# Slot counts for the per-group tiles in a software-pipelined GNN-then-GAT kernel with a hand-ordered tensor engine

A Trainium2 kernel in Tile, reviewed for correctness before it was run.

## The reference

~~~python
import numpy as np
import jax
import jax.numpy as jnp
def _softmax(x, axis=-1):
    return jax.nn.softmax(x, axis=axis)
def _gelu(x):
    return jax.nn.gelu(x, approximate=True)
def _silu(x):
    return jax.nn.silu(x)
def _sigmoid(x):
    return jax.nn.sigmoid(x)
def _layernorm(x, axis=-1, eps=1e-5):
    m = jnp.mean(x, axis=axis, keepdims=True)
    v = jnp.var(x, axis=axis, keepdims=True)
    return (x - m) / jnp.sqrt(v + eps)
def _scatter_add(tgt, idx, src, axis=0):
    return tgt.at[idx].add(src)
def _segment_sum(src, seg, n):
    return jax.ops.segment_sum(src, seg, n)
kernel_name = 'mk_adj_preln_d2_adj_256_6af9d3'
def setup_inputs(seed: int = 0):
    np.random.seed(seed)
    _w = jnp.asarray
    def _rec_inputs():
        import jax
        import jax.numpy as jnp
        _gk = jax.random.key(seed)
        x = -0.0002928 + 1 * jax.random.normal(jax.random.fold_in(_gk, 1), (128, 128, 256), jnp.float32)
        _a = jax.random.bernoulli(jax.random.fold_in(_gk, 2), 0.03125, (128, 128, 128))
        _a = jnp.logical_or(_a, jnp.swapaxes(_a, -1, -2))
        _a = jnp.logical_or(_a, jnp.eye(128, dtype=bool))
        _af = _a.astype(jnp.float32)
        _af = _af * jax.random.uniform(jax.random.fold_in(_gk, 3), (128, 128, 128), jnp.float32, 0.05, 1)
        adj = _af
        return x, adj
    x, adj = _rec_inputs()
    def _L0_gnn_setup():
        import jax, jax.numpy as jnp
        import numpy as np
        key = jax.random.key(seed)
        k1, k2, k3, k4 = jax.random.split(key, 4)
        B, N, F_in, F_out = (8, 2048, 256, 256)
        x = jax.random.normal(k1, (B, N, F_in), dtype=jnp.float32)
        adj = jax.random.uniform(k2, (B, N, N), dtype=jnp.float32)
        stdv = 1.0 / np.sqrt(F_out)
        weight = jax.random.uniform(k3, (F_in, F_out), dtype=jnp.float32, minval=-stdv, maxval=stdv)
        bias = jax.random.uniform(k4, (F_out,), dtype=jnp.float32, minval=-stdv, maxval=stdv)
        return {'x': x, 'adj': adj, 'weight': weight, 'bias': bias}
    _L0_gnn_all = _L0_gnn_setup()
    _L0_gnn_in = {k: v for k, v in _L0_gnn_all.items() if k in ('weight', 'bias', )}
    del _L0_gnn_all
    def _L1_gnn_setup():
        import jax, jax.numpy as jnp
        import numpy as np
        DIM = 256
        HEADS = 8
        BS = 8
        N = 1024
        NEG = -1000000000.0
        key = jax.random.key(seed)
        ks = jax.random.split(key, 8)
        feats = jax.random.normal(ks[0], (BS, N, DIM), dtype=jnp.float32)
        adj_mat = (jax.random.uniform(ks[1], (BS, N, N)) < 0.1).astype(jnp.float32)
        s = 1.0 / np.sqrt(DIM)
        fc_w = jax.random.normal(ks[2], (DIM, DIM * HEADS), dtype=jnp.float32) * s
        fc_b = jnp.zeros((DIM * HEADS,), dtype=jnp.float32)
        q_w = jax.random.normal(ks[3], (DIM, 1), dtype=jnp.float32) * s
        q_b = jnp.zeros((1,), dtype=jnp.float32)
        k_w = jax.random.normal(ks[4], (DIM, 1), dtype=jnp.float32) * s
        k_b = jnp.zeros((1,), dtype=jnp.float32)
        fp_w = jax.random.normal(ks[5], (DIM * HEADS, DIM), dtype=jnp.float32) * (1.0 / np.sqrt(DIM * HEADS))
        fp_b = jnp.zeros((DIM,), dtype=jnp.float32)
        return {'feats': feats, 'adj_mat': adj_mat, 'fc_w': fc_w, 'fc_b': fc_b, 'q_w': q_w, 'q_b': q_b, 'k_w': k_w, 'k_b': k_b, 'fp_w': fp_w, 'fp_b': fp_b}
    _L1_gnn_all = _L1_gnn_setup()
    _L1_gnn_in = {k: v for k, v in _L1_gnn_all.items() if k in ('fc_w', 'fc_b', 'q_w', 'q_b', 'k_w', 'k_b', 'fp_w', 'fp_b', )}
    del _L1_gnn_all
    return {
        "x": x,
        "adj": adj,
        "L0_gnn_weight": _L0_gnn_in["weight"],
        "L0_gnn_bias": _L0_gnn_in["bias"],
        "L1_gnn_fc_w": _L1_gnn_in["fc_w"],
        "L1_gnn_fc_b": _L1_gnn_in["fc_b"],
        "L1_gnn_q_w": _L1_gnn_in["q_w"],
        "L1_gnn_q_b": _L1_gnn_in["q_b"],
        "L1_gnn_k_w": _L1_gnn_in["k_w"],
        "L1_gnn_k_b": _L1_gnn_in["k_b"],
        "L1_gnn_fp_w": _L1_gnn_in["fp_w"],
        "L1_gnn_fp_b": _L1_gnn_in["fp_b"],
    }
def reference(x, adj, L0_gnn_weight, L0_gnn_bias, L1_gnn_fc_w, L1_gnn_fc_b, L1_gnn_q_w, L1_gnn_q_b, L1_gnn_k_w, L1_gnn_k_b, L1_gnn_fp_w, L1_gnn_fp_b):
    import jax
    import jax.numpy as jnp
    def _L0_gnn_ref(x, adj, weight, bias):
        import jax, jax.numpy as jnp
        import numpy as np
        support = jnp.einsum('bni,io->bno', x, weight)
        out = jnp.einsum('bnm,bmo->bno', adj, support)
        return out + bias
    def _L1_gnn_ref(feats, adj_mat, fc_w, fc_b, q_w, q_b, k_w, k_b, fp_w, fp_b):
        import jax, jax.numpy as jnp
        import numpy as np
        DIM = 256
        HEADS = 8
        BS = 8
        N = 1024
        NEG = -1000000000.0
        bs, n, dim = feats.shape
        feat_proj = (feats @ fc_w + fc_b).reshape(bs, n, HEADS, dim).transpose(0, 2, 1, 3)
        q = feat_proj @ q_w + q_b
        k = feat_proj @ k_w + k_b
        logits = q + jnp.swapaxes(k, -1, -2)
        masked = logits + (1.0 - adj_mat[:, None]) * NEG
        masked = jax.nn.leaky_relu(masked, negative_slope=0.01)
        attn = jax.nn.softmax(masked, axis=-1)
        out = attn @ feat_proj
        out = out.transpose(0, 2, 1, 3).reshape(bs, n, HEADS * dim)
        out = out @ fp_w + fp_b + feats
        return jax.nn.sigmoid(out)
    h = jnp.maximum(_layernorm(x, axis=-1), 0.0)
    x = x + _L0_gnn_ref(h, adj, L0_gnn_weight, L0_gnn_bias)
    h = jnp.maximum(_layernorm(x, axis=-1), 0.0)
    x = x + _L1_gnn_ref(h, adj, L1_gnn_fc_w, L1_gnn_fc_b, L1_gnn_q_w, L1_gnn_q_b, L1_gnn_k_w, L1_gnn_k_b, L1_gnn_fp_w, L1_gnn_fp_b)
    return x
_drawn_inputs = setup_inputs
def setup_inputs(seed=0):
    import zlib
    import numpy as np
    out = dict(_drawn_inputs(seed))
    spreads = {'L1_gnn_fc_b': (0.0, 0.661), 'L1_gnn_fp_b': (0.0, 0.646)}
    factors = {'L0_gnn_bias': 2.747}
    for name, (base, spread) in spreads.items():
        noise = np.random.default_rng([zlib.crc32(name.encode()), seed]).standard_normal(out[name].shape)
        drawn = base * np.exp(spread * noise) if base else spread * noise
        out[name] = jnp.asarray(drawn.astype(out[name].dtype))
    for name, factor in factors.items():
        out[name] = (out[name] * factor).astype(out[name].dtype)
    return out
~~~

## The kernel before

This version deadlocked:

~~~text
DeadlockException: Deadlock detected!
Tile xg_1850 (needed by I-1851, InstDMACopy from kernel.py::65) is waiting for a slot of tag 'xg' (without tag= or offset=, a tile's tag is its name) of pool 'io' (bufs=2); all of that tag's slots are held by xg_1388, xg_926.
Tile x1_1042 (needed by I-1048, InstTensorTensor from kernel.py::224) is waiting for a slot of tag 'x1' (without tag= or offset=, a tile's tag is its name) of pool 'group' (bufs=2); all of that tag's slots are held by x1_447, x1_609.
Tile ag_2314 (needed by I-2315, InstDMACopy from kernel.py::67) is waiting for a slot of tag 'ag' (without tag= or offset=, a tile's tag is its name) of pool 'io' (bufs=2); all of that tag's slots are held by ag_1390, ag_1852.
Tile mask_1884 (needed by I-1885, InstTensorScalarPtr from kernel.py::194) is waiting for a slot of tag 'mask' (without tag= or offset=, a tile's tag is its name) of pool 'group' (bufs=2); all of that tag's slots are held by mask_1422, mask_960.
If the tiles on a line above must be live at the same time, raise bufs= for their tag or give some of them another tag.
  line 467, in kernel: with _tile.TileContext(nc) as tc:
~~~

~~~python
from contextlib import ExitStack
import concourse.bass as bass
import concourse.tile as tile
from concourse import mybir
from concourse.bass import ts
from concourse.masks import make_identity
from concourse._compat import with_exitstack
FP = mybir.dt.float32
AF = mybir.ActivationFunctionType
ALU = mybir.AluOpType
AX = mybir.AxisListType
PSUM = bass.MemoryType.PSUM
P = 128
D = 256
NC = D // P
H = 8
HD = H * D
GB = 4
Q = 32
NB = P // Q
NEG = -1000000000.0
EPS = 1e-5
@with_exitstack
def gnn_then_gat_kernel(
    ctx: ExitStack,
    tc: tile.TileContext,
    x: bass.AP,
    adj: bass.AP,
    w0: bass.AP,
    b0: bass.AP,
    fc_w: bass.AP,
    fc_b: bass.AP,
    q_w: bass.AP,
    q_b: bass.AP,
    k_w: bass.AP,
    k_b: bass.AP,
    fp_w: bass.AP,
    fp_b: bass.AP,
    out: bass.AP,
):
    nc = tc.nc
    NG = x.shape[0] // GB
    const = ctx.enter_context(tc.tile_pool(name="const", bufs=1))
    io = ctx.enter_context(tc.tile_pool(name="io", bufs=2))
    ident = const.tile([P, P], FP, name="ident")
    make_identity(nc, ident)
    eps = const.tile([P, 1], FP, name="eps")
    nc.vector.memset(eps, EPS)
    w0_sb = const.tile([P, NC, D], FP, name="w0_sb")
    nc.sync.dma_start(w0_sb, w0.rearrange("(c p) o -> p c o", p=P))
    b0_bc = const.tile([P, D], FP, name="b0_bc")
    nc.sync.dma_start(b0_bc, b0.partition_broadcast(P))
    fpb_bc = const.tile([P, D], FP, name="fpb_bc")
    nc.sync.dma_start(fpb_bc, fp_b.partition_broadcast(P))
    wt = [const.tile([P, H, P], FP, name=f"wt{m}") for m in range(7)]
    wqk = const.tile([P, NC, Q], FP, name="wqk")
    nc.vector.memset(wqk, 0.0)
    mq = const.tile([P, 1], FP, name="mq")
    mk = const.tile([P, 1], FP, name="mk")
    lb = const.tile([P, 1], FP, name="lb")
    rb = const.tile([P, 1], FP, name="rb")
    heads = const.tile([P, H], FP, name="heads")
    def load(g):
        xg = io.tile([P, GB, D], FP, name="xg", tag="xg")
        nc.sync.dma_start(xg, x[ts(g, GB)].rearrange("b n d -> n b d"))
        ag = io.tile([P, GB, P], FP, name="ag", tag="ag")
        nc.sync.dma_start(ag, adj[ts(g, GB)].rearrange("b n m -> n b m"))
        return xg, ag
    with tc.tile_pool(name="setup", bufs=1) as sp, tc.tile_pool(
        name="setup_ps", bufs=2, space=PSUM
    ) as spp:
        NK = HD // P
        fcw = sp.tile([P, NC, HD], FP, name="fcw")
        nc.sync.dma_start(fcw, fc_w.rearrange("(c p) e -> p c e", p=P))
        fpq = sp.tile([P, NK, D + 2], FP, name="fpq")
        nc.sync.dma_start(fpq[:, :, 0:D], fp_w.rearrange("(k p) o -> p k o", p=P))
        qk_col = sp.tile([P, NC, 2], FP, name="qk_col")
        nc.sync.dma_start(qk_col[:, :, 0:1], q_w.rearrange("(c p) o -> p c o", p=P))
        nc.sync.dma_start(qk_col[:, :, 1:2], k_w.rearrange("(c p) o -> p c o", p=P))
        fcb = sp.tile([NK, P], FP, name="fcb")
        nc.sync.dma_start(fcb, fc_b.rearrange("(k p) -> k p", p=P))
        qkb = sp.tile([P, 2], FP, name="qkb")
        nc.sync.dma_start(qkb[:, 0:1], q_b.partition_broadcast(P))
        nc.sync.dma_start(qkb[:, 1:2], k_b.partition_broadcast(P))
        for k in range(NK):
            nc.gpsimd.tensor_copy(fpq[:, k, D : D + 2], qk_col[:, k % NC, :])
        fcwT = sp.tile([P, NK, D], FP, name="fcwT")
        b12 = sp.tile([P, H, P], FP, name="b12")
        for k2 in range(NK // 2):
            tp = spp.tile([P, 2, NC, P], FP, name="tp", tag="tp")
            for kk in range(2):
                for c in range(NC):
                    nc.tensor.transpose(tp[:, kk, c, :], fcw[:, c, ts(2 * k2 + kk, P)], ident)
            nc.vector.tensor_copy(
                fcwT[:, ts(k2, 2), :], tp.rearrange("p k c d -> p k (c d)")
            )
        for h in range(H):
            for c in range(NC):
                mp = spp.tile([P, D + 2], FP, name="mp", tag="mp")
                for kk in range(NC):
                    nc.tensor.matmul(
                        mp,
                        lhsT=fcwT[:, NC * h + kk, ts(c, P)],
                        rhs=fpq[:, NC * h + kk, :],
                        start=(kk == 0),
                        stop=(kk == NC - 1),
                    )
                nc.scalar.copy((wt[0], wt[1])[c][:, h, :], mp[:, 0:P])
                nc.scalar.copy((b12, wt[2])[c][:, h, :], mp[:, P:D])
                nc.vector.tensor_copy(wqk[:, c, h : h + 1], mp[:, D : D + 1])
                nc.vector.tensor_copy(wqk[:, c, H + h : H + h + 1], mp[:, D + 1 : D + 2])
        nc.vector.tensor_tensor(wt[4], b12, wt[0], ALU.subtract)
        nc.vector.tensor_tensor(wt[6], wt[2], b12, ALU.subtract)
        nc.vector.tensor_tensor(wt[5], wt[2], wt[4], ALU.subtract)
        nc.vector.tensor_tensor(wt[3], wt[1], wt[5], ALU.subtract)
        fcbT_ps = spp.tile([P, NK], FP, name="fcbT_ps", tag="tp")
        nc.tensor.transpose(fcbT_ps, fcb, ident[0:NK, 0:NK])
        fcbT = sp.tile([P, NK], FP, name="fcbT")
        nc.vector.tensor_copy(fcbT, fcbT_ps)
        fcb_bc = sp.tile([P, NK, P], FP, name="fcb_bc")
        nc.vector.tensor_copy(fcb_bc, fcbT.unsqueeze(2).to_broadcast([P, NK, P]))
        bqk = sp.tile([P, 2 * H], FP, name="bqk")
        bp = spp.tile([P, D], FP, name="bp", tag="mp")
        for k in range(NK):
            nc.tensor.matmul(
                bp, lhsT=fcb_bc[:, k, :], rhs=fpq[:, k, 0:D], start=(k == 0), stop=(k == NK - 1)
            )
        nc.vector.tensor_tensor(fpb_bc, bp, fpb_bc, ALU.add)
        qp = spp.tile([P, H, 2], FP, name="qp", tag="tp")
        for h in range(H):
            for kk in range(NC):
                nc.tensor.matmul(
                    qp[:, h, :],
                    lhsT=fcb_bc[:, NC * h + kk, :],
                    rhs=qk_col[:, kk, :],
                    start=(kk == 0),
                    stop=(kk == NC - 1),
                )
        nc.vector.tensor_tensor(
            bqk.rearrange("p (two h) -> p two h", two=2),
            qp.rearrange("p h two -> p two h"),
            qkb.unsqueeze(2).to_broadcast([P, 2, H]),
            ALU.add,
        )
        rows = sp.tile([P, Q], FP, name="rows")
        nc.vector.tensor_reduce(
            rows, ident.rearrange("p (g r) -> p r g", r=Q), AX.X, ALU.add
        )
        nc.vector.tensor_reduce(mq, rows[:, 0:H], AX.X, ALU.add)
        nc.vector.tensor_reduce(mk, rows[:, H : 2 * H], AX.X, ALU.add)
        nc.vector.tensor_tensor(heads, rows[:, 0:H], rows[:, H : 2 * H], ALU.add)
        sel = sp.tile([P, 2 * H], FP, name="sel")
        nc.vector.tensor_tensor(sel, rows[:, 0 : 2 * H], bqk, ALU.mult)
        bias = sp.tile([P, 1], FP, name="bias")
        nc.vector.tensor_reduce(bias, sel, AX.X, ALU.add)
        nc.vector.scalar_tensor_tensor(lb, bias, mq, mk, ALU.mult, ALU.add)
        nc.vector.scalar_tensor_tensor(rb, bias, mk, mq, ALU.mult, ALU.add)
    gp = ctx.enter_context(tc.tile_pool(name="group", bufs=2))
    at = ctx.enter_context(tc.tile_pool(name="attention", bufs=2))
    small = ctx.enter_context(tc.tile_pool(name="small", bufs=3))
    un = ctx.enter_context(tc.tile_pool(name="unit", bufs=2))
    ps_m = ctx.enter_context(tc.tile_pool(name="ps_m", bufs=6, space=PSUM))
    ps_o = ctx.enter_context(tc.tile_pool(name="ps_o", bufs=1, space=PSUM))
    def norm_relu(src, dst):
        st = small.tile([P, GB, 6], FP, name="st", tag="st")
        mv = small.tile([P, GB, 2], FP, name="mv", tag="mv")
        for b in range(GB):
            nc.vector.bn_stats(st[:, b, :], src[:, b, :])
            nc.vector.bn_aggr(mv[:, b, :], st[:, b, :])
        rstd = small.tile([P, GB], FP, name="rstd", tag="rstd")
        nc.scalar.activation(rstd, mv[:, :, 1], AF.Sqrt, bias=eps)
        nc.vector.reciprocal(rstd, rstd)
        for b in range(GB):
            nc.vector.tensor_scalar(
                dst[:, b, :], src[:, b, :], mv[:, b, 0:1], 0.0, ALU.subtract, ALU.max
            )
            nc.scalar.activation(
                dst[:, b, :], dst[:, b, :], AF.Copy, scale=rstd[:, b : b + 1]
            )
    def pre_a(g):
        s = {}
        s["xg"], s["ag"] = load(g)
        s["h"] = gp.tile([P, GB, D], FP, name="h", tag="h")
        norm_relu(s["xg"], s["h"])
        nc.gpsimd.tensor_tensor(
            s["xg"], s["xg"], b0_bc.unsqueeze(1).to_broadcast([P, GB, D]), ALU.add
        )
        tp = ps_m.tile([P, GB, P], FP, name="adj_ps", tag="m")
        for b in range(GB):
            nc.tensor.transpose(tp[:, b, :], s["ag"][:, b, :], ident)
        s["adjT"] = gp.tile([P, GB, P], FP, name="adjT", tag="adjT")
        nc.scalar.copy(s["adjT"], tp)
        s["mask"] = gp.tile([P, GB, P], FP, name="mask", tag="mask")
        nc.gpsimd.tensor_scalar(s["mask"], s["ag"], -1.0, -NEG, ALU.add, ALU.mult)
        return s
    def pre_b1(s):
        s["ahT"] = gp.tile([P, GB, NC, P], FP, name="ahT", tag="ahT", bufs=1)
        for b2 in range(GB // 2):
            pp = ps_m.tile([P, 2, NC, P], FP, name="ah_ps", tag="m")
            for bb in range(2):
                b = 2 * b2 + bb
                for c in range(NC):
                    nc.tensor.matmul(
                        pp[:, bb, c, :],
                        lhsT=s["h"][:, b, ts(c, P)],
                        rhs=s["adjT"][:, b, :],
                        start=True,
                        stop=True,
                    )
            nc.scalar.copy(s["ahT"][:, ts(b2, 2)], pp)
    def pre_b2(s):
        s["x1"] = gp.tile([P, GB, D], FP, name="x1", tag="x1")
        for b2 in range(GB // 2):
            op = ps_m.tile([P, 2, D], FP, name="x1_ps", tag="m")
            for bb in range(2):
                for c in range(NC):
                    nc.tensor.matmul(
                        op[:, bb, :],
                        lhsT=s["ahT"][:, 2 * b2 + bb, c, :],
                        rhs=w0_sb[:, c, :],
                        start=(c == 0),
                        stop=(c == NC - 1),
                    )
            nc.vector.tensor_tensor(
                s["x1"][:, ts(b2, 2), :], op, s["xg"][:, ts(b2, 2), :], ALU.add
            )
        s["h2"] = gp.tile([P, GB, D], FP, name="h2", tag="h2")
        norm_relu(s["x1"], s["h2"])
    def pre_c1(s):
        s["h2T"] = gp.tile([P, GB, NC, P], FP, name="h2T", tag="h2T", bufs=1)
        for b2 in range(GB // 2):
            tp = ps_m.tile([P, 2, NC, P], FP, name="h2T_ps", tag="m")
            for bb in range(2):
                for c in range(NC):
                    nc.tensor.transpose(
                        tp[:, bb, c, :], s["h2"][:, 2 * b2 + bb, ts(c, P)], ident
                    )
            nc.scalar.copy(s["h2T"][:, ts(b2, 2)], tp)
    def pre_c2(s):
        qk = ps_m.tile([P, P], FP, name="qk_ps", tag="m")
        for b in range(GB):
            for c in range(NC):
                nc.tensor.matmul(
                    qk[ts(b, Q), :],
                    lhsT=wqk[:, c, :],
                    rhs=s["h2T"][:, b, c, :],
                    start=(c == 0),
                    stop=(c == NC - 1),
                )
        s["left"] = gp.tile([P, P], FP, name="left", tag="left")
        nc.vector.tensor_scalar(s["left"], qk, mq, lb, ALU.mult, ALU.add)
        kr = small.tile([P, P], FP, name="kr", tag="kr")
        nc.vector.tensor_scalar(kr, qk, mk, rb, ALU.mult, ALU.add)
        s["right"] = gp.tile([P, NB, H, Q], FP, name="right", tag="right", bufs=1)
        nc.gpsimd.tensor_tensor(
            s["right"],
            heads.unsqueeze(1).unsqueeze(3).to_broadcast([P, NB, H, Q]),
            kr.rearrange("p (j c) -> p j c", c=Q).unsqueeze(2).to_broadcast([P, NB, H, Q]),
            ALU.mult,
        )
    def logits(s, half):
        if half == 0:
            s["a"] = [
                at.tile([P, NB, 2, H, Q], FP, name="attn", tag="attn", bufs=3)
                for _ in range(GB // 2)
            ]
        js = ts(half, NB // 2)
        lp = [ps_m.tile([P, NB // 2, H, Q], FP, name="logits", tag="m") for _ in range(GB)]
        for b in range(GB):
            nc.tensor.matmul(
                lp[b],
                lhsT=s["left"][ts(b, Q), :],
                rhs=s["right"][ts(b, Q), js],
                start=True,
                stop=True,
            )
        for b in range(GB):
            nc.vector.tensor_tensor(
                s["a"][b // 2][:, js, b % 2],
                lp[b],
                s["mask"][:, b, :]
                .rearrange("p (j c) -> p j c", c=Q)[:, js]
                .unsqueeze(2)
                .to_broadcast([P, NB // 2, H, Q]),
                ALU.add,
            )
    def softmax(s, b):
        a = s["a"][b // 2][:, :, b % 2]
        nc.vector.scalar_tensor_tensor(a, a, 0.01, a, ALU.mult, ALU.max)
        nmax = small.tile([P, H], FP, name="nmax", tag="nmax")
        nc.vector.tensor_reduce(
            nmax, a.rearrange("p j h c -> p h j c"), AX.XY, ALU.max, negate=True
        )
        total = small.tile([P, H], FP, name="total", tag="total")
        for h in range(H):
            nc.scalar.activation(
                a[:, :, h, :], a[:, :, h, :], AF.Exp,
                bias=nmax[:, h : h + 1], accum_out=total[:, h : h + 1],
            )
        nc.vector.reciprocal(total, total)
        nc.gpsimd.tensor_tensor(
            a, a, total.unsqueeze(1).unsqueeze(3).to_broadcast([P, NB, H, Q]), ALU.mult
        )
    def move(s, pair):
        ab = at.tile([P, NB, 2, H, Q], FP, name="attnB", tag="attnB")
        for i in range(NB):
            for j in range(NB):
                nc.sync.dma_start(ab[ts(j, Q), i], s["a"][pair][ts(i, Q), j])
        s["ab", pair] = ab
    def turn(s, pair):
        s["aT", pair] = []
        for bb in range(2):
            aT = at.tile([P, H, P], FP, name="attnT", tag="attnT", bufs=4)
            nc.vector.transpose(
                aT.rearrange("p h (i r) -> p i h r", r=Q), s["ab", pair][:, :, bb]
            )
            s["aT", pair].append(aT)
    HU = H // 2
    def aggregate(u, b, c):
        s, pair, half = u["s"], u["pair"], u["half"]
        gp_ = ps_m.tile([P, HU, P], FP, name="g_ps", tag="m")
        nc.tensor.matmul(
            gp_,
            lhsT=s["h2"][:, 2 * pair + b, ts(c, P)],
            rhs=s["aT", pair][b][:, ts(half, HU), :],
            start=True,
            stop=True,
        )
        f = u["f"]
        def new(m):
            f[m] = un.tile([P, HU, P], FP, name=f"f{m}", tag=f"f{m}")
            return f[m]
        if (b, c) == (0, 0):
            nc.scalar.copy(new(0), gp_)
        elif (b, c) == (1, 1):
            nc.scalar.copy(new(3), gp_)
        elif (b, c) == (1, 0):
            nc.vector.tensor_tensor(new(4), gp_, f[3], ALU.add)
            nc.vector.tensor_tensor(new(6), f[0], gp_, ALU.subtract)
            nc.gpsimd.tensor_tensor(new(5), f[4], f[0], ALU.subtract)
        else:
            nc.scalar.copy(new(1), gp_)
            nc.gpsimd.tensor_tensor(new(2), f[1], f[5], ALU.subtract)
    SLOT = [0, 4, 5, 6, 3, 1, 2]
    def multiply(u, m):
        half = u["half"]
        if half == 0 and m == 0:
            u["s"]["acc", u["pair"]] = ps_o.tile([P, 8, P], FP, name="acc", tag="acc")
        acc = u["s"]["acc", u["pair"]]
        for h in range(HU):
            nc.tensor.matmul(
                acc[:, SLOT[m], :],
                lhsT=u["f"][m][:, h, :],
                rhs=wt[m][:, half * HU + h, :],
                start=(half == 0 and h == 0 and m in (0, 1)),
                stop=(half == 1 and h == HU - 1 and m in (4, 2)),
            )
    def combine(u, m):
        s, pair = u["s"], u["pair"]
        acc = s["acc", pair]
        z = s["z"][:, ts(pair, 2), :].rearrange("p b (h o) -> p (b h) o", o=P)
        def add(o, a, b):
            nc.vector.tensor_tensor(o, a, b, ALU.add)
        p = lambda m: acc[:, SLOT[m], :]
        if m == 4:
            w = s["w"] = small.tile([P, 3, P], FP, name="w", tag="w", bufs=2)
            u2 = small.tile([P, P], FP, name="u2", tag="u2", bufs=2)
            nc.vector.tensor_copy(w[:, 0], p(0))
            add(u2, p(5), w[:, 0])
            add(w[:, 2], p(6), u2)
            add(w[:, 1], p(4), u2)
            add(z[:, 3], p(4), w[:, 2])
        elif m == 2:
            add(z[:, 0:3], acc[:, 4:7, :], s["w"])
    def unit(u, before, chores):
        order = [("g", 0, 0), 0, 5, ("g", 1, 1), 6, 4, ("g", 1, 0), 1, 3, ("g", 0, 1), 2]
        chores = list(chores)
        for i, o in enumerate(order):
            if isinstance(o, tuple):
                if u is not None:
                    aggregate(u, o[1], o[2])
            elif before is not None:
                multiply(before, o)
                if before["half"] == 1:
                    combine(before, o)
            for at_, f in chores:
                if at_ == i:
                    f()
        if before is not None and before["half"] == 1:
            residual(before["s"], before["pair"])
    def residual(s, pair):
        js = ts(pair, 2)
        nc.gpsimd.tensor_tensor(
            s["h2"][:, js], s["h2"][:, js], fpb_bc.unsqueeze(1).to_broadcast([P, 2, D]), ALU.add
        )
        nc.gpsimd.tensor_tensor(s["z"][:, js], s["z"][:, js], s["h2"][:, js], ALU.add)
    def finish(s, g):
        nc.scalar.activation(s["z"], s["z"], AF.Sigmoid)
        nc.gpsimd.tensor_tensor(s["z"], s["z"], s["x1"], ALU.add)
        nc.sync.dma_start(out[ts(g, GB)].rearrange("b n d -> n b d"), s["z"])
    cur = pre_a(0)
    pre_b1(cur)
    nxt = pre_a(1) if NG > 1 else None
    pre_b2(cur)
    pre_c1(cur)
    pre_c2(cur)
    logits(cur, 0)
    logits(cur, 1)
    softmax(cur, 0)
    softmax(cur, 1)
    move(cur, 0)
    turn(cur, 0)
    last = before = None
    ctx.enter_context(tc.manual_schedule(engines={mybir.EngineType.PE}))
    for g in range(NG):
        box = {}
        def ahead():
            if g + 2 < NG:
                box["after"] = pre_a(g + 2)
        n = nxt
        cur["z"] = gp.tile([P, GB, D], FP, name="z", tag="z")
        chores = [
            [(6, lambda: softmax(cur, 2))],
            [(0, lambda: softmax(cur, 3)), (1, lambda: move(cur, 1)), (10, lambda: turn(cur, 1))],
            [],
            [(1, ahead)],
        ]
        if n is not None:
            chores[0] += [(1, lambda: pre_b1(n)), (4, lambda: pre_b2(n)), (9, lambda: pre_c1(n))]
            chores[1] += [(2, lambda: pre_c2(n)), (7, lambda: logits(n, 0))]
            chores[2] += [
                (1, lambda: logits(n, 1)),
                (4, lambda: softmax(n, 0)),
                (8, lambda: softmax(n, 1)),
                (9, lambda: move(n, 0)),
            ]
            chores[3] += [(8, lambda: turn(n, 0))]
        if last is not None:
            chores[1] += [(4, lambda: finish(last, g - 1))]
        for i in range(4):
            u = {"s": cur, "pair": i // 2, "half": i % 2, "f": {}}
            unit(u, before, chores[i])
            before = u
        last, cur, nxt = cur, nxt, box.get("after")
    unit(None, before, [])
    finish(last, NG - 1)
_INS = [
    "x", "adj", "L0_gnn_weight", "L0_gnn_bias", "L1_gnn_fc_w", "L1_gnn_fc_b", "L1_gnn_q_w",
    "L1_gnn_q_b", "L1_gnn_k_w", "L1_gnn_k_b", "L1_gnn_fp_w", "L1_gnn_fp_b",
]
_OUTS = [((128, 128, 256), "float32")]
def kernel(**inputs):
    import numpy as _np
    import concourse.bacc as _bacc
    import concourse.tile as _tile
    from concourse import mybir as _mybir
    from concourse.bass_utils import run_bass_kernel_spmd as _run
    nc = _bacc.Bacc("TRN2", target_bir_lowering=False, num_devices=1)
    arrays, args = {}, []
    for name in _INS:
        a = _np.ascontiguousarray(inputs[name])
        arrays[f"in_{name}_dram"] = a
        args.append(nc.dram_tensor(f"in_{name}_dram", a.shape, _mybir.dt.from_np(a.dtype), kind="ExternalInput").ap())
    for i, (shape, dtype) in enumerate(_OUTS):
        dt = _mybir.dt.from_np(_np.dtype(dtype))
        args.append(nc.dram_tensor(f"out_{i}_dram", shape, dt, kind="ExternalOutput").ap())
    with _tile.TileContext(nc) as tc:
        gnn_then_gat_kernel(tc, *args)
    r = _run(nc, [arrays], core_ids=[0])
    got = tuple(r.results[0][f"out_{i}_dram"] for i in range(len(_OUTS)))
    return got[0]
~~~

## The change

The kernel runs a graph convolution and then an 8-head graph attention layer over 128 graphs, four at a time. Work on the next group is threaded between the matmuls of the current group, and the tensor engine keeps exactly the order in which the code is written. This version gives the residual tile `x1` a third slot. The next group can then produce its `x1` while the current group uses its own and the group before still awaits its final add and store.

~~~diff
--- before.py
+++ after.py
@@ -208,9 +208,9 @@
                         stop=True,
                     )
             nc.scalar.copy(s["ahT"][:, ts(b2, 2)], pp)
     def pre_b2(s):
-        s["x1"] = gp.tile([P, GB, D], FP, name="x1", tag="x1")
+        s["x1"] = gp.tile([P, GB, D], FP, name="x1", tag="x1", bufs=3)
         for b2 in range(GB // 2):
             op = ps_m.tile([P, 2, D], FP, name="x1_ps", tag="m")
             for bb in range(2):
                 for c in range(NC):
~~~

## The check

The check is the build for the chip, then a run in the instruction-level simulator with its race detector on. The run must end, and the outputs must be finite and agree with the reference within bounds. The ways it can end:

A. it passes
B. a data race: two accesses to the same memory (SBUF, PSUM or DRAM) that nothing orders, a PSUM bank conflict among them
C. a semaphore race: a wait that different increments can meet, or an increment or clear that is not ordered with a wait and can change what the wait sees
D. deadlock or hang: instructions wait on each other for ever, whether the build finds the cycle, the simulator stops, or the run times out
E. NaN or inf turns up in an output or on the way
F. wrong values: finite, but they differ from the reference by more than the check allows
G. a read of memory that was never written or still holds another tile's data, or an access out of bounds
H. the build refuses the kernel: no space, an operand or instruction that the hardware rules do not allow, or a check of the builder such as low-precision accumulation
I. the chip stops the program with an error

## The review, before the run

**What the change closes.** At trip g, `pre_b2(n)` writes `x1` of group g+1 in unit 0. `finish(last, g - 1)` still reads `x1` of group g-1 in unit 1. Three groups are live, so `bufs=3` is the right count. The reported waits on `xg`, `ag` and `mask` concern later groups held up behind group 2, and should clear once group 2 advances.

**Least trusted place: `h2`, in the same function.** `s["h2"] = gp.tile([P, GB, D], FP, name="h2", tag="h2")` keeps the pool's two slots. Its last accessor is `residual`, which adds the bias into `h2` and then adds `h2` into `z`.

Take g=1: last is group 0, cur is group 1 and n is group 2. On entry to unit 0, `before` is group 0's pair 1, half 1.
- Steps 1 and 4 emit `pre_b1(n)` and `pre_b2(n)`. `x1` of group 2 now gets its slot, and `norm_relu(s["x1"], s["h2"])` wants to write `h2` of group 2.
- `h2` of group 1 holds one slot, because its aggregates have only begun. `h2` of group 0 holds the other until `residual(before["s"], before["pair"])`, which runs after the whole `order` loop.
- That residual reads `z[:, 0:3]`, written by `combine(before, 2)`. The combine needs `multiply(before, 2)`, which is step 10, the last entry of `order`.
- Chore `(9, lambda: pre_c1(n))` emits transposes of `s["h2"]` of group 2 at step 9, ahead of step 10.

`manual_schedule(engines={mybir.EngineType.PE})` keeps the tensor engine in written order, so the cycle closes. The transposes of `h2`(2) wait for its write. That write waits for the slot of `h2`(0), whose release waits for `residual(0, 1)`. The residual waits for `multiply(before, 2)`, which stands behind the transposes.

No reordering on the vector, scalar or GpSimd queues breaks this. The earlier report could not show it, because the write of `h2`(2) depends on the `x1`(2) that was itself blocked. The build should find the deadlock at g=1.

**Other slots.**
- `xg`, `h`, `adjT`: group g+1's tiles are consumed in unit 0 and group g+2's are written in unit 3. Two suffice.
- `mask`: last read by `logits(n, 1)` in unit 2, before `pre_a(g + 2)` in unit 3. Safe.
- `ahT`, `h2T`, `right` at one slot: each is produced and consumed before the next group's producer. Safe.
- `z`: first written by group g's combine in unit 2, after `finish` of g-1 in unit 1. Two suffice.
- `attn` at three: pair 0 of cur is released by `move(cur, 0)` before `logits(n, 0)`, and pair 1 by `move(cur, 1)`. Safe.
- `acc` at one: the last combine of a pair precedes the next pair's first multiply. Safe.

**Space.** The PSUM pools take 6 banks plus 2 for `acc`, exactly 8. SBUF comes to about 34 KB const, 12 io, 58 group, 57 attention, 6 small and 29 unit. That is about 192 KiB per partition, under the roughly 208 KiB usable per the Trainium skill's "SBUF — State Buffer". The extra `x1` slot costs 4 KiB and fits.

**PSUM accumulation.** `start` is set only for m 0 and m 1, the first write in each of `acc`'s two banks. The other slots find cleared bits and overwrite, the idiom allowed by "PSUM — Partial Sum Buffer" in the Trainium skill. `qk` uses a separate quadrant per graph.

**Numerics.** `(adj - 1) * 1e9` equals the reference mask term. Leaky ReLU as max(0.01a, a) is right, and the row maximum is subtracted before the exponential. Relu before scaling by the positive `rstd` is equivalent. Nothing here would fail first.

**Ordering.** Tile's dependency tracking covers these tile accesses. The partition-block moves use separate DMAs.

Chances: A 4, B 1, C 0.5, D 90, E 0.5, F 1.5, G 0.5, H 1.5, I 0.5.

Forecast: D.

## The result

The version deadlocked.

~~~text
DeadlockException: Deadlock detected!
Tile ag_2314 (needed by I-2315, InstDMACopy from kernel.py::67) is waiting for a slot of tag 'ag' (without tag= or offset=, a tile's tag is its name) of pool 'io' (bufs=2); all of that tag's slots are held by ag_1390, ag_1852.
Tile mask_1884 (needed by I-1885, InstTensorScalarPtr from kernel.py::194) is waiting for a slot of tag 'mask' (without tag= or offset=, a tile's tag is its name) of pool 'group' (bufs=2); all of that tag's slots are held by mask_1422, mask_960.
Tile h2_1055 (needed by I-1069, InstTensorScalarPtr from kernel.py::174) is waiting for a slot of tag 'h2' (without tag= or offset=, a tile's tag is its name) of pool 'group' (bufs=2); all of that tag's slots are held by h2_460, h2_622.
Tile xg_2312 (needed by I-2313, InstDMACopy from kernel.py::65) is waiting for a slot of tag 'xg' (without tag= or offset=, a tile's tag is its name) of pool 'io' (bufs=2); all of that tag's slots are held by xg_1388, xg_1850.
If the tiles on a line above must be live at the same time, raise bufs= for their tag or give some of them another tag.
  line 467, in kernel: with _tile.TileContext(nc) as tc:
~~~

## The repair

A later version passed the same check. Against the failing version:

~~~diff
--- before.py
+++ after.py
@@ -224,7 +224,7 @@
             nc.vector.tensor_tensor(
                 s["x1"][:, ts(b2, 2), :], op, s["xg"][:, ts(b2, 2), :], ALU.add
             )
-        s["h2"] = gp.tile([P, GB, D], FP, name="h2", tag="h2")
+        s["h2"] = gp.tile([P, GB, D], FP, name="h2", tag="h2", bufs=3)
         norm_relu(s["x1"], s["h2"])
     def pre_c1(s):
         s["h2T"] = gp.tile([P, GB, NC, P], FP, name="h2T", tag="h2T", bufs=1)
~~~

## Why

**The fault.** `s["h2"] = gp.tile([P, GB, D], FP, name="h2", tag="h2")` takes the pool's two slots, but three groups' `h2` tiles are live at once. The change raised `x1` to three and left `h2`, allocated in the same function, at two.

**Which tiles.** Only `pre_b2` makes `h2` tiles: once before the loop (group 0), then once in each trip but the last, for group g+1. The tool names 460, 622 and 1055. The steady step per trip is 462 (`xg` 926, 1388, 1850, 2312). The gaps here are 162 and 433, which fits the prologue, trip 0 and trip 1. So `h2_460`, `h2_622` and `h2_1055` belong to groups 0, 1 and 2. The waiting write is the `nc.vector.tensor_scalar(` into `dst` in `norm_relu`, the line 174 instruction.

**Code order in unit 0 of trip g=1.** `before` is group 0, pair 1, half 1.
1. The chore at step 4, `pre_b2(n)`, writes `h2` of group 2. This is the waiter.
2. The chore at step 9, `pre_c1(n)`, transposes that `h2` on the tensor engine.
3. Step 10, the last of `order`, is `multiply(before, 2)`, followed by `combine(before, 2)`, which writes `z[:, 0:3]`.
4. After the loop, `residual(before["s"], before["pair"])` reads that `z` and makes the last access to `h2` of group 0. This is what the holder is waiting for.

The waiter therefore stands before the holder's last access in the code. That alone could be harmless where ready work may be reordered. `manual_schedule(engines={mybir.EngineType.PE})` keeps the tensor engine in written order, and this closes the cycle:
- The transposes wait for the write of `h2`(2), which waits for the slot of `h2`(0).
- That slot waits for `residual`, which waits for `combine(before, 2)` and so for `multiply(before, 2)`.
- That multiply stands behind the transposes.

The other slot cannot help: `h2`(1) is used by group 1's aggregates and residuals later in trip 1 and in trip 2.

**The other three lines of the message follow from this.** By the same count, `xg_2312` and `ag_2314` are group 5, held off by groups 3 and 4. `mask_1884` is group 4, held off by groups 2 and 3. Their last readers need tensor-engine work behind the stuck transposes. `xg_926` (group 2) was a holder in the earlier report and is gone here, so `x1` of group 2 did get written.

**The repair.** `bufs=3` on `h2` gives group 2 its own slot. The transposes, the multiply and the residual then run in order. Three are enough: `h2`(g+2) is first written in unit 0 of trip g+1, while `residual` for group g-1 comes at the end of unit 0 of trip g. This is a cure, since the tiles really are live together. It is the only line that differs, and that version passed.

**The `x1` line.** `bufs=3` on `x1` is not the fault, and its report line vanished with it. By reading, two `x1` slots would still deadlock even with three for `h2`, because `finish(last, g - 1)` needs the same residual. That combination was not run. Moving `pre_c1(n)` behind step 10 instead of adding a slot is also not run.

## On a chip

The fault never reaches a chip, because the exception is raised on leaving `TileContext`, while the kernel is being built. If the same order were forced through with semaphores, the tensor engine would wait for an `h2` that depends on its own later matmul. The Trainium skill's "Debugging Trainium Hangs" names unsatisfiable dependencies as a cause of a hang; this was not run.

## The review in hindsight

The review was right in letter and cause. The deciding step was to take the last accessor of `h2`, "`residual`, which adds the bias into `h2` and then adds `h2` into `z`", and to follow it back to `multiply(before, 2)` at step 10. It then noticed that `pre_c1(n)` sits at step 9 on an engine kept in written order.

It also explained why the earlier message did not list `h2`: "the write of `h2`(2) depends on the `x1`(2) that was itself blocked." The new message bears this out, with `x1` gone and `h2` in its place. Its prediction of g=1 agrees with the tile numbers counted above.

It judged the reported `xg`, `ag` and `mask` waits to be consequences, and the passing repair left those counts alone.

## What to carry to other kernels

When a deadlock report leads to one more slot for a tag, recount every other tag that the same stage writes. A tile whose first write depends on the blocked one may stay out of the report until that one has its slot, as `h2` did here. Count a tile's life to its last access, read or write, here a residual add after the unit's last matmul. On an engine held to written order, check whether an earlier instruction there needs a slot that only a later instruction there can lead to freeing.
